# A change to a kernel

A Trainium2 kernel in raw Bass. Each change is traced through the code before it is run; then its result is given, and at the end why.

## The inputs

From the reference program:

~~~python
kernel_name = 'mk_decoder_preln_d1_seqx_r4_3ccc3a'
~~~

The reference program's inputs, by name, type and shape:

~~~text
x: float32 [16, 128, 1024]
ctx_4096: float32 [16, 128, 1024]
L0_attn_w_q_down: float32 [1024, 384]
L0_attn_w_q_up_nope: float32 [384, 4096]
L0_attn_w_q_up_rope: float32 [384, 2048]
L0_attn_w_kv_down: float32 [1024, 128]
L0_attn_w_k_rope: float32 [1024, 64]
L0_attn_w_uk: float32 [4096, 128]
L0_attn_w_uv: float32 [4096, 128]
L0_attn_w_out: float32 [4096, 1024]
L0_ffn_k0: bool [1024, 1024]
L0_ffn_s0: float32 []
L0_ffn_k1: bool [1024, 1024]
L0_ffn_s1: float32 []
L0_ffn_k2: bool [1024, 1024]
L0_ffn_s2: float32 []
~~~

## The kernel

This version passes the check below. Parts that the changes do not touch are left out, as marked.

~~~python
from contextlib import ExitStack
import numpy as np
import concourse.bass as bass
from concourse import mybir
F32 = mybir.dt.float32
F32R = mybir.dt.float32r
U8 = mybir.dt.uint8
I32 = mybir.dt.int32
ACT = mybir.ActivationFunctionType
ALU = mybir.AluOpType
AX_X = mybir.AxisListType.X
P = 128
BATCHES, SEQ, D = 16, 128, 1024
TOKENS = BATCHES * SEQ
KT = D // P
HEADS, QL, KVL, DN, DR, DV = 32, 384, 128, 128, 64, 128
# ... lines 17 to 20 left out
PAIR = 2
# ... lines 22 to 25 left out
CPG = CHUNKS // GROUPS
# ... lines 27 to 32 left out
KEYS, UNUSED = 2 * QT * CH, 2 * QT * CH + CH
KV_HI, KV_LO = UNUSED + CH, UNUSED + 2 * CH
KR_HI, KR_LO = UNUSED + 3 * CH, UNUSED + 4 * CH
PACK = KR_LO + CH
def as_f32(ap):
    return ap.bitcast(F32)
def three_passes(pe, out, w_hi, w_lo, x_hi, x_lo, first, last):
    pe.matmul(out, w_hi, x_hi, start=first, stop=False)
    pe.matmul(out, w_hi, x_lo, start=False, stop=False)
    return pe.matmul(out, w_lo, x_hi, start=False, stop=last)
def decoder(nc, a, scratch, out_d):
# ... lines 44 to 46 left out
    STEPS, UNITS, ROPES = 8, 4, CPG
# ... lines 48 to 53 left out
    UK, ITEM_A, ITEM_B = QL, QL + KVL, DV + D
# ... lines 55 to 87 left out
    with ctx:
# ... lines 89 to 91 left out
        def at(offset, name, shape, dt=F32):
            return nc.alloc_sbuf_tensor_at(name, shape, dt, offset=first_byte + offset)
        def home(offset, name, shape, dt=F32):
            return at(HOME + offset, name, shape, dt)
        ident, mask, cos, sin = (at(TABLES + 512 * i, name, [P, SEQ]) for i, name in enumerate(
            ("at_ident", "at_mask", "at_cos", "at_sin")))
        row_stats = at(TABLES + 2560, "at_row_stats", [P, 3, 2, PARTS])
        nmax, sums, rsum = ([row_stats[:, j, i] for i in range(2)] for j in range(3))
        limits = at(TABLES + 2656, "at_limits", [P, 8])
        eps, power = limits[:, 0:1], limits[:, 4:8]
        tok = home(0, "at_tok", [P, CPG, PACK], F32R)
# ... lines 103 to 113 left out
        pT_hi = home(161792, "at_pT_hi", [P, CH], F32R)
        pT_lo = home(163840, "at_pT_lo", [P, CH], F32R)
# ... lines 116 to 120 left out
        uv_hi = at(TABLES + 2048, "ab_uv_hi", [P, DV], F32R)
# ... lines 122 to 177 left out
        turned, value = bank("at_turned"), bank("at_value")
        outb = [bank(f"at_out{i}") for i in range(2)]
        down = [score[:, 2 * i:2 * i + 2].rearrange("p a b s -> p (a b s)") for i in range(2)] + [
            turned[:], value[:], outb[0][:]]
        prep_turned = outb[1]
        cr_turned, cr_out = qbank, [turned, value]
        cr_score, cr_pT = score[:, 0, 0], score[:, 2, 0]
        cr_out_last = down[0]
        ff_turned, ff_lin, ff_out = outb, qbank, [turned, value]
# ... lines 187 to 215 left out
        turn_ready, pT_hi_done, pT_lo_done = sem("at_turn_ready"), sem("at_pT_hi_done"), sem("at_pT_lo_done")
        value_ready, val_hi_done, val_lo_done = (sem(f"at_{n}") for n in ("value_ready", "val_hi_done", "val_lo_done"))
# ... lines 218 to 275 left out
        NORMS = list(NORMS_IN_LAST.values()) + [n for b in range(BATCHES) for n in NORMS_IN_CROSS.get(b, ())]
# ... lines 277 to 306 left out
        def opens(m, s, step=0):
            return isinstance(m, int) and (m, s) == (0, step)
        def absorbed(kind, s):
            if kind == "full":
                return ABSORB.get(s)
            return ABSORB[s] if kind == "switch" and s == 0 else None
        def group_of(kind, s):
            return 1 if kind in ("later", "last") or (kind == "switch" and s >= STEPS) else 0
        @block.sync
        def _(sp):
# ... lines 317 to 334 left out
            def load_tokens(c, lo, hi, done):
                sp.dma_start(as_f32(tok[:, c, lo:hi]), tok_d[c][:, lo:hi]).then_inc(done[c], 16)
# ... lines 337 to 372 left out
            def preparation():
# ... lines 374 to 399 left out
                def store_queries(i):
                    sp.wait_ge(tok_lo, 4 * i + QT)
                    sp.dma_start(tok_d[i][:, 0:KEYS], as_f32(tok[:, i, 0:KEYS])).then_inc(cq_out[i], 16)
                def store_keys(i):
# ... lines 404 to 408 left out
                    sp.dma_start(tok_d[i][:, KV_HI:PACK], as_f32(tok[:, i, KV_HI:PACK])).then_inc(key_out[i], 16)
# ... lines 410 to 455 left out
            def full_quad(q):
# ... lines 457 to 465 left out
                if isinstance(q, int):
# ... lines 467 to 481 left out
            def switch_quad(m):
# ... lines 483 to 499 left out
                load_tokens(0, KV_HI, KR_HI, kv_in)
# ... lines 501 to 516 left out
                load_tokens(1, KV_HI, KR_HI, kv_in)
# ... lines 518 to 612 left out
            for t in range(BPC):
                for n, (lo, hi) in enumerate(COLUMNS if t < BPC - 1 else LAST_COLUMNS):
                    cols = slice(lo, hi)
                    sp.wait_ge(ff_summed, 2 * (BPC * c + t) + n + 1)
                    sp.dma_start(out_chunks[c][:, t, cols], ff_x[c % 2][:, t, cols]).then_inc(y_out[c % 2], 16)
# ... lines 618 to 620 left out
        def _(pe):
# ... lines 622 to 644 left out
            def project(i, m, k):
# ... lines 646 to 653 left out
                if m == 0 and s < 2:
                    cols = slice(0, P)
                    pe.wait_ge(prep_turn_hi, hi_at["x", s] + 1)
                    pe.matmul(down[0], w_hi[:, k, cols], x_hi, start=k == 0, stop=False)
                    pe.matmul(down[0], w_lo[:, k, cols], x_hi, start=False, stop=False)
                    pe.wait_ge(prep_turn_taken, lo_at["x", s] + 1)
                    ins = pe.matmul(down[0], w_hi[:, k, cols], x_lo, start=False, stop=False)
                elif m < 4:
                    cols = slice(m * P, (m + 1) * P)
                    ins = three_passes(pe, down[m], w_hi[:, k, cols], w_lo[:, k, cols], x_hi, x_lo,
# ... lines 664 to 666 left out
                        pe.wait_ge(w_lo_done, 2 * (0, 1, 2, 3, 4, 6).index(k) + 2)
                    both = w_hi[:, k, 4 * P:5 * P]
                    pe.matmul(down[m], both, x_hi, start=k == 0, stop=False)
                    ins = pe.matmul(down[m], both, x_lo, start=False, stop=k == KT - 1)
                if k == KT - 1:
                    ins.then_inc(down_ready, 1)
                elif m == 4:
                    ins.then_inc(tile_used, 1)
            def absorb_pair(i, use, taken):
                for h in range(2):
                    if not (isinstance(taken, int) and taken + h <= 0):
                        pe.wait_ge(q_taken, taken + h)
                    at = h * ITEM_A
                    for k in range(QT):
                        ins = pe.matmul(qbank[(use + h) % 2][:, k * P:(k + 1) * P],
                                        ring[i][:, at + k * P:at + (k + 1) * P],
                                        ring[i][:, at + UK:at + UK + KVL], start=True, stop=True)
                    ins.then_inc(ab_mm, 1)
            def absorb_head(i, use, taken):
                for n in range(2):
                    pe.wait_ge(q_taken, taken + n)
                    pe.matmul(qbank[(use + n) % 2][:], ring[i][:, 0:DV], ring[i][:, DV + n * CH:DV + (n + 1) * CH],
                              start=True, stop=True).then_inc(ab_mm, 1)
            def absorb_half(m, s, n, i, use, taken):
                pe.wait_ge(w_lo_done, cuts(m, s, n))
                pe.wait_ge(q_taken, taken)
                low = ring_low[i]
                three_passes(pe, qbank[use % 2][:], uv_hi[:], low[:, 0:DV], proj_hi[:],
                             low[:, DV + n * CH:DV + (n + 1) * CH], True, True).then_inc(ab_mm, 1)
            def latent(u, h, use, taken):
                pair, c = place(2 * u)
                pe.wait_ge(q_taken, taken)
                for k in range(QT):
                    cols = slice(h * QL + k * P, h * QL + (k + 1) * P)
                    ins = three_passes(pe, qbank[use % 2][:], wabs[pair][:, 0, cols], wabs[pair][:, 1, cols],
                                       tok[:, c, CQ_HI + k * CH:CQ_HI + (k + 1) * CH],
                                       tok[:, c, CQ_LO + k * CH:CQ_LO + (k + 1) * CH], k == 0, k == QT - 1)
                ins.then_inc(ql_mm, 1)
            def rope_half(c, half, use, taken):
                pe.wait_ge(q_taken, taken)
                for k in range(QT):
                    cols = slice((2 * k + half) * P, (2 * k + half + 1) * P)
                    ins = three_passes(pe, qbank[use % 2][:], wqr[:, 0, cols], wqr[:, 1, cols],
                                       tok[:, c, CQ_HI + k * CH:CQ_HI + (k + 1) * CH],
                                       tok[:, c, CQ_LO + k * CH:CQ_LO + (k + 1) * CH], k == 0, k == QT - 1)
                ins.then_inc(rope_mm, 1)
            def rope(c, use, taken):
                for half in range(2):
                    rope_half(c, half, use + half, taken + half)
            def scores(m, s, group, taken):
                pair, c = place(s)
                u = s // 2
                if not (isinstance(m, int) and STEPS * m + s == 0):
                    pe.wait_ge(score_taken, STEPS * m + s)
                pe.wait_ge(q_taken, taken)
                if s % UNITS == 0:
                    if group:
                        pe.wait_ge(key_in[c], 2 * 16)
                    pe.wait_ge(qrope_in[c], 64 * (m + s // STEPS + 1))
                if s == UNITS and not group:
                    pe.wait_ge(kr_lo, N)
                    pe.wait_ge(tok_lo, 4 * N)
                keys = compressed[c]
                rope_keys = tok[:, c, KR_HI:KR_HI + 2 * CH].rearrange("p (part t) -> p part t", part=2)
                for bl in range(2):
                    cols = batch_cols(s, bl)
                    for h in range(PAIR):
                        j = bl * PAIR + h
                        pe.matmul(score[:, j], qrope[c][:, pair * PAIR + h, cols], rope_keys[:, :, cols],
                                  start=True, stop=False)
                        ins = pe.matmul(score[:, j, 0], qlat[u % 2][:, h, cols], keys[:, cols], start=False, stop=True)
                ins.then_inc(score_ready, 1)
            def turn(m, s):
                pe.wait_ge(probs_ready, STEPS * m + s + 1)
                for j in range(PARTS):
                    ins = pe.transpose(turned[:, j * SEQ:(j + 1) * SEQ], probs[s % 2][:, j, :], ident[:])
                ins.then_inc(turn_ready, 1)
            def values(m, s, group):
                _, c = place(s)
                if group:
# ... lines 747 to 759 stand in the diff
                for n in range(2):
                    pe.wait_ge(added, 4 * (STEPS * m + s) + 2 * bl + n + 1)
                    for h in range(PAIR):
                        at = slice((bl * PAIR + h) * SEQ, (bl * PAIR + h + 1) * SEQ)
                        cols = slice(h * D + n * CH, h * D + (n + 1) * CH)
                        ins = three_passes(pe, outb[n][:], val_hi[s % 2][:, at], val_lo[s % 2][:, at],
                                           wvo[pair][:, 0, cols], wvo[pair][:, 1, cols],
                                           h == 0, h == PAIR - 1)
                    ins.then_inc(out_ready, 1)
            def preparation():
                pe.wait_ge(eps_set, 1)
                for n in (CH, CH, CH // 2):
                    pe.matmul(qbank[1][:, 0:n], kv_raw[:, 0:P], kv_raw[:, 0:n], start=True, stop=True)
                first = USES_PREPARED
                for i in range(N):
                    for k in range(KT if i < N - 1 else KT - 2):
                        for m in range(5):
                            project(i, m, k)
                            if i and (k, m) == VALUES_BEHIND[i]:
                                turn_kv(i - 1)
                            if m == MEANS_BEHIND[i] and k == SPREAD_AT[i]:
                                spread_means(i)
                            if m == RDEVS_BEHIND[i] and k == SPREAD_AT[i]:
                                spread_rdevs(i)
                        if beside := BESIDE.get((i, k)):
                            what, n = beside
                            if what == "A":
                                pe.wait_ge(ring_in[n], 16)
                                absorb_pair(n, 2 * n, 2 * n - 1)
                            elif what == "B":
                                pe.wait_ge(ring_in[n], 32)
                                absorb_head(n, 4 + 2 * n, 3 + 2 * n)
                            elif what == "rope":
                                pe.wait_ge(wqr_lo, 1)
                                pe.wait_ge(tok_lo, 4 * (N - 2) + QT)
                                rope(0, first, first - 1)
                            else:
                                latent(n // 2, n % 2, first + 2 + n, first + 1 + n)
                for m in range(5):
                    for k in (KT - 2, KT - 1):
                        project(N - 1, m, k)
            def opening():
                first = USES_PREPARED
                pe.wait_ge(down_taken, taken(N - 1, 1))
                pe.wait_ge(tok_lo, 4 * (N - 1))
                pe.wait_ge(kr_lo, N - 1)
                scores(0, 0, 0, first + 4)
                latent(1, 0, first + 4, first + 3)
                latent(1, 1, first + 5, first + 4)
                scores(0, 1, 0, first + 4)
                pe.wait_ge(down_taken, taken(N - 1, 4))
                turn(0, 0)
                pe.wait_ge(tok_lo, 4 * (N - 1) + QT)
                rope_half(1, 0, first + 6, first + 5)
                rope_half(1, 1, first + 7, first + 6)
                turn_kv(N - 1)
                values(0, 0, 0)
                pe.wait_ge(ring_in[0], 48)
                absorb_head(0, first + 8, first + 7)
            def slot(m, s, end, kind, first):
                use = USE[kind]
                if s + 1 < end:
                    turn(m, s + 1)
# ... lines 823 to 828 stand in the diff
                elif s in (0, 2):
                    pe.wait_ge(wvo_in[pair], 16 * (m - QUADS + 1))
                output(m, s, 0)
                u = s // 2 + 2
                if u < end // 2:
                    taken = use[s] - 1
                    if kind in ("switch", "later") and u >= UNITS and s % 2 == 0:
                        pe.wait_ge(wabs_in[place(2 * u)[0]], 16 * (m - QUADS + 2))
# ... lines 837 to 845 stand in the diff
                    absorb_half(m, s, 0, (AHEAD + part[3]) % 2, use[s] + 1, first + use[s])
                output(m, s, 1)
                if s in ROPE_AT and end > STEPS:
                    if kind == "full":
                        pe.wait_ge(wqr_lo, m + 2)
                    else:
                        pe.wait_ge(wqr_in, 16 * (m - QUADS + 2))
                        if kind == "switch":
                            pe.wait_ge(cq_in[ROPE_AT[s]], 16)
                    rope(ROPE_AT[s], use[s] + 1, first + use[s])
                if part:
                    what, _, _, at = part
                    i, bank_use = (AHEAD + at) % 2, use[s] + 1
                    if what == "A":
                        pe.wait_ge(ring_in[i], 16 * (ITEMS // 2 * m + (AHEAD + at) // 2 + 1))
                        absorb_pair(i, bank_use, first + bank_use - 1)
                    else:
                        absorb_half(m, s, 1, i, bank_use + 1, first + bank_use)
            def cross_turn(b):
                pe.wait_ge(cr_hn_ready, b + 1)
                if b == 0:
                    pe.wait_ge(q_taken, first_use_later(LAST) + len(USE["last"]))
                for half in range(2):
                    if b:
                        pe.wait_ge(cr_turn_taken, 2 * b - 1 + half)
                    for j in range(4):
                        k = half * 4 + j
                        ins = pe.transpose(cr_turned[half][:, j * P:(j + 1) * P], cr_hn[b % 2][:, k * P:(k + 1) * P],
                                           ident[:])
                    ins.then_inc(cr_turn_ready, 1)
            def cross_scores(b):
                pe.wait_ge(cr_key_in[b % 4], 16 * (b // 4 + 1))
                for k in range(KT):
                    if k % 4 == 0:
                        pe.wait_ge(cr_turn_taken, 2 * b + k // 4 + 1)
                    ins = pe.matmul(cr_score, cr_qT[b % 2][:, k, :], cr_ctx[b % 4][:, D + k * P:D + (k + 1) * P],
                                    start=k == 0, stop=k == KT - 1)
                ins.then_inc(cr_score_ready, 1)
            def cross_probs(b):
                pe.wait_ge(cr_exp_ready, b + 1)
                if b:
                    pe.wait_ge(cr_pT_taken, b)
                pe.transpose(cr_pT, cr_probs[b % 2][:], ident[:]).then_inc(cr_pT_ready, 1)
            def cross_output(b, n):
                pe.wait_ge(cr_pT_taken, b + 1)
                if n == 0:
                    pe.wait_ge(cr_value_in[b % 4], 16 * (b // 4 + 1))
                if b and (b, n) != (BATCHES - 1, 1):
                    pe.wait_ge(cr_summed, 2 * (b - 1) + n + 1)
                pe.matmul(cr_out_last if (b, n) == (BATCHES - 1, 1) else cr_out[n][:], cr_weights[b % 2][:], cr_ctx[b % 4][:, n * CH:(n + 1) * CH],
                          start=True, stop=True).then_inc(cr_out_ready, 1)
            def feed_turn(c, t, half):
                pe.wait_ge(ff_hn_ready, BPC * c + t + 1)
                if c == 0 and t == 0:
                    pe.wait_ge(added, 4 * ALL_STEPS + 2)
                if t:
                    pe.wait_ge(ff_turn_lo, 2 * BPC * c + 2 * (t - 1) + half + 1)
                for j in range(4):
                    k = half * 4 + j
                    ins = pe.transpose(ff_turned[half][:, j * P:(j + 1) * P], normed(c, t)[:, k * P:(k + 1) * P], ident[:])
                ins.then_inc(ff_turn_ready, 1)
            def cross():
                for b in range(BATCHES):
                    cross_scores(b)
                    if b + 2 < BATCHES:
                        cross_turn(b + 2)
                    if b == BATCHES - 2:
                        for half in range(2):
                            feed_turn(0, b - FIRST_TILE, half)
                    if b:
                        cross_output(b - 1, 0)
                    if b == BATCHES - 1:
                        for half in range(2):
                            feed_turn(0, b - FIRST_TILE, half)
                    cross_probs(b)
                    if b:
                        cross_output(b - 1, 1)
                    if FIRST_TILE <= b < BATCHES - 2:
                        for half in range(2):
                            feed_turn(0, b - FIRST_TILE, half)
# ... lines 926 to 994 left out
        def _(act):
# ... lines 996 to 1024 left out
            def query(i, m):
                act.wait_ge(scaled, 5 * i + m + 1)
                act.activation(tok[:, i % CPG, CQ_HI + m * CH:CQ_HI + (m + 1) * CH], out_of(i, m)[:],
# ... lines 1028 to 1039 left out
            def rope_keys(i):
                act.wait_ge(rot_ready, i + 1)
                act.activation(tok[0:DR, i % CPG, KR_HI:KR_HI + CH], rot_of(i)[:], ACT.Copy)
                act.activation(tok[DR:P, i % CPG, KR_HI:KR_HI + CH], rot_of(i)[:], ACT.Copy).then_inc(kr_hi, 1)
            def kv_values(i):
                act.wait_ge(prep_turn_ready, turn_at["kv", i] + 1)
                act.activation(tok[:, i % CPG, KV_HI:KV_HI + CH], prep_turned[:], ACT.Copy).then_inc(prep_turn_hi, 1)
# ... lines 1047 to 1051 left out
            def take_head(h, use, part):
                for n in range(2):
                    at = h % 2 * D + n * CH
                    act.wait_ge(ab_mm, part + n + 1)
                    act.activation(wvo[h // 2][:, 0, at:at + CH], qbank[(use + n) % 2][:], ACT.Copy).then_inc(ab_hi, 1)
# ... lines 1057 to 1064 left out
            def rope(m, c, moved):
                at = ROPES * m + c
                if moved is not None:
                    act.wait_ge(parts_out[1 - c], moved)
                for half in range(2):
                    act.wait_ge(rope_sum, 2 * at + half + 1)
# ... lines 1071 to 1078 left out
            def turn(m, s):
                act.wait_ge(turn_ready, STEPS * m + s + 1)
                act.activation(pT_hi[:], turned[:], ACT.Copy).then_inc(pT_hi_done, 1)
            def values(m, s):
                act.wait_ge(value_ready, STEPS * m + s + 1)
                act.activation(val_hi[s % 2][:], value[:], ACT.Copy).then_inc(val_hi_done, 1)
# ... lines 1085 to 1141 left out
            def opening():
# ... lines 1143 to 1150 left out
                values(0, 0)
                take_head(2, first + 8, 8)
                rope(0, 1, 16)
            def slot(m, s, end, kind, first):
                use = USE[kind]
                if s + 1 < end:
                    turn(m, s + 1)
                part = absorbed(kind, s)
                if part:
                    what, h, ahead, at = part
                    i, count = (AHEAD + at) % 2, 2 * (AHEAD + ITEMS * m + at)
                if part and what == "B":
                    act.wait_ge(ring_in[i], 16 * (ITEMS // 2 * m + (AHEAD + at) // 2 + 1))
# ... lines 1164 to 1166 left out
                if s + 2 < end:
                    exps(m, s + 2)
                if s // 2 + 2 < end // 2:
                    latent(m, s // 2 + 2, s % 2, use[s])
                if s + 1 < end:
                    values(m, s + 1)
# ... lines 1173 to 1176 left out
                if s - 1 in ROPE_AT and end > STEPS:
# ... lines 1178 to 1189 left out
                if s == 0 and kind == "full":
# ... lines 1191 to 1280 left out
        def _(pool):
# ... lines 1282 to 1295 left out
            def query(i, m):
                c = i % CPG
                pool.wait_ge(tok_hi, 4 * i + m + 1)
                pool.tensor_tensor(tok[:, c, CQ_LO + m * CH:CQ_LO + (m + 1) * CH], out_of(i, m)[:],
                                   as_f32(tok[:, c, CQ_HI + m * CH:CQ_HI + (m + 1) * CH]),
# ... lines 1301 to 1304 left out
            def rope_keys_low(i):
                c = i % CPG
                pool.wait_ge(kr_hi, i + 1)
                pool.tensor_tensor(tok[0:DR, c, KR_LO:KR_LO + CH], rot_of(i)[:],
                                   as_f32(tok[0:DR, c, KR_HI:KR_HI + CH]), ALU.subtract).then_inc(kr_lo, 1)
            def cut_half(m, s, n, i):
# ... lines 1311 to 1314 left out
                cols = slice(DV + n * CH, DV + (n + 1) * CH)
                pool.tensor_tensor(low[:, cols], ring[i][:, cols], as_f32(proj_hi[:]), ALU.subtract).then_inc(w_lo_done, 1)
# ... lines 1317 to 1329 left out
            def rope_low(m, c):
                at = ROPES * m + c
                for half in range(2):
                    pool.wait_ge(rope_hi, 2 * at + half + 1)
# ... lines 1334 to 1357 left out
            def slot(m, s, end, kind, first):
                finish = s - 1 in ROPE_AT and end > STEPS
                part = absorbed(kind, s)
# ... lines 1361 to 1363 left out
                if finish:
                    rope_sums(first + USE[kind][s - 1] + 3)
# ... lines 1366 to 1369 left out
                if s + 2 < end and not opens(m, s):
# ... lines 1371 to 1376 left out
                if s == 0 and kind == "full":
                    cut_rope(m + 1)
            for c in range(CPG):
                ins = pool.memset(as_f32(tok[DR:P, c, KR_LO:KR_LO + CH]), 0.0)
# ... lines 1381 to 1433 left out
        def _(dve):
# ... lines 1435 to 1479 left out
            def query(i, m):
                c = i % CPG
                dve.wait_ge(tok_hi, 4 * i + m + 1)
                dve.tensor_tensor(tok[:, c, CQ_LO + m * CH:CQ_LO + (m + 1) * CH], out_of(i, m)[:],
                                  as_f32(tok[:, c, CQ_HI + m * CH:CQ_HI + (m + 1) * CH]),
# ... lines 1485 to 1508 left out
            def kv_values(i):
                c = i % CPG
                dve.wait_ge(prep_turn_hi, hi_at["kv", i] + 1)
                dve.tensor_tensor(tok[:, c, KV_LO:KV_LO + CH], prep_turned[:],
                                  as_f32(tok[:, c, KV_HI:KV_HI + CH]), ALU.subtract).then_inc(prep_turn_taken, 1)
            def take_pair(p, use, part):
                for h in range(2):
                    cols = slice(h * QL, (h + 1) * QL)
                    dve.wait_ge(ab_hi, part + h + 1)
                    dve.tensor_tensor(wabs[p][:, 1, cols], qbank[(use + h) % 2][:, 0:QL], as_f32(wabs[p][:, 0, cols]),
                                      ALU.subtract).then_inc(q_taken, 1)
            def take_head(h, use, part):
                for n in range(2):
                    cols = slice(h % 2 * D + n * CH, h % 2 * D + (n + 1) * CH)
                    dve.wait_ge(ab_hi, part + n + 1)
                    dve.tensor_tensor(wvo[h // 2][:, 1, cols], qbank[(use + n) % 2][:], as_f32(wvo[h // 2][:, 0, cols]),
# ... lines 1525 to 1563 left out
            def turn(m, s):
                dve.wait_ge(pT_hi_done, STEPS * m + s + 1)
                dve.tensor_tensor(pT_lo[:], turned[:], as_f32(pT_hi[:]), ALU.subtract).then_inc(pT_lo_done, 1)
            def values(m, s):
                dve.wait_ge(val_hi_done, STEPS * m + s + 1)
                dve.tensor_tensor(val_lo[s % 2][:], value[:], as_f32(val_hi[s % 2][:]),
                                  ALU.subtract).then_inc(val_lo_done, 1)
            def add(m, s, bl, n, g):
# ... lines 1572 to 1574 left out
                at = acc[:, BPC * c + 2 * (s % 2) + bl, n * CH:(n + 1) * CH]
                dve.wait_ge(out_ready, 4 * (STEPS * m + s) + 2 * bl + n + 1)
                dve.tensor_tensor(at, outb[n][:], at, ALU.add).then_inc(added, 1)
# ... lines 1578 to 1622 left out
            def opening():
# ... lines 1624 to 1636 left out
                values(0, 0)
                kv_values(N - 1)
                dve.wait_ge(val_lo_done, 1)
# ... lines 1640 to 1643 left out
            def slot(m, s, end, kind, first):
                use = USE[kind]
                g = group_of(kind, s)
                if s + 1 < end:
                    turn(m, s + 1)
                if s + 2 < end:
# ... lines 1650 to 1655 left out
                if end == STEPS and s in MOMENTS_IN_STEPS:
# ... lines 1657 to 1659 left out
                if s + 2 < end:
                    recip(m, s + 2)
                add(m, s, 0, 1, g)
                if s // 2 + 2 < end // 2:
                    latent(m, s // 2 + 2, s % 2, use[s])
                if s + 1 < end:
                    values(m, s + 1)
# ... lines 1667 to 1670 left out
                if s in ROPE_AT and end > STEPS:
                    c = ROPE_AT[s]
                    rope(m + 1, c, use[s] + 1, 2 * (ROPES * (m + 1) + c))
                if part := absorbed(kind, s):
                    what, h, _, at = part
                    count = 2 * (AHEAD + ITEMS * m + at)
# ... lines 1677 to 1702 left out
            def cross_add(b):
                dve.wait_ge(cr_rtotal_ready, b + 1)
                for n in range(2):
                    cols = slice(n * CH, (n + 1) * CH)
# ... lines 1707 to 1711 left out
                    dve.scalar_tensor_tensor(out=x2_of(b)[:, cols], in0=of, scalar=cr_rtotal[:, b:b + 1],
                                             in1=x1_of(b)[:, cols], op0=ALU.mult, op1=ALU.add).then_inc(cr_summed, 1)
# ... lines 1714 to 1738 left out
            def feed_turn(c, t, half):
                cols = slice(t * P, (t + 1) * P)
                dve.wait_ge(ff_turn_hi, 2 * BPC * c + 2 * t + half + 1)
                dve.tensor_tensor(act_lo[c % 2][half][:, :, cols], ff_turned[half][:].rearrange("p (k s) -> p k s", k=4),
                                  as_f32(act_hi[c % 2][half][:, :, cols]), ALU.subtract).then_inc(ff_turn_lo, 1)
# ... lines 1744 to 1778 left out
            def feed():
                for c in range(CHUNKS):
# ... lines 1781 to 1784 left out
                    for t in range(BPC):
                        last = (c, t) == (CHUNKS - 1, BPC - 1)
                        for n, (lo, hi) in enumerate(LAST_COLUMNS if last else COLUMNS):
                            at = ff_x[c % 2][:, t, lo:hi]
                            dve.wait_ge(ff_out_ready, 2 * BPC * c + 2 * t + n + 1)
                            dve.scalar_tensor_tensor(out=at, in0=ff_out[n % 2][:, 0:hi - lo], scalar=scale[:, 2:3],
                                                     in1=at, op0=ALU.mult, op1=ALU.add).then_inc(ff_summed, 1)
# ... lines 1792 to 1804 left out
def build(nc, a, out):
    def scratch(name, shape):
        return nc.dram_tensor(name, shape, F32, kind="Internal").ap()
# ... lines 1808 to 1830 left out
def kernel(x, ctx_4096, L0_attn_w_q_down, L0_attn_w_q_up_nope, L0_attn_w_q_up_rope, L0_attn_w_kv_down,
# ... lines 1832 to 1857 left out
    a = {name: nc.dram_tensor(f"in_{name}", v.shape, mybir.dt.from_np(v.dtype), kind="ExternalInput").ap()
         for name, v in arrays.items()}
    out = nc.dram_tensor("out", [TOKENS, D], F32, kind="ExternalOutput").ap()
# ... lines 1861 to 1863 left out
~~~

## The check

Each version is built for the chip and then run in the instruction-level simulator with its race detector on. The run must end, and the outputs must be finite and agree with the reference within bounds. A version can fail by a data race, a semaphore race, a deadlock, NaN or inf, wrong values, a read of memory that it has not written, or a refusal by the build. The simulator fills memory that was never written with NaN and refuses most reads of bytes that still belong to an earlier tile.

## Change 1, to the kernel above

~~~diff
--- before.py
+++ after.py
@@ -747,13 +747,16 @@
                     pe.wait_ge(kv_in[c], 16)
                 elif s == UNITS:
                     pe.wait_ge(prep_turn_taken, lo_at["kv", N - 1] + 1)
-                pe.wait_ge(pT_lo_done, STEPS * m + s + 1)
                 for bl in range(2):
                     cols = batch_cols(s, bl)
                     at = slice(bl * PAIR * SEQ, (bl + 1) * PAIR * SEQ)
-                    ins = three_passes(pe, value[:, at], tok[:, c, KV_HI + cols.start:KV_HI + cols.stop],
-                                       tok[:, c, KV_LO + cols.start:KV_LO + cols.stop],
-                                       pT_hi[:, at], pT_lo[:, at], True, True)
+                    kv_hi = tok[:, c, KV_HI + cols.start:KV_HI + cols.stop]
+                    pe.wait_ge(pT_hi_done, STEPS * m + s + 1)
+                    pe.matmul(value[:, at], kv_hi, pT_hi[:, at], start=True, stop=False)
+                    pe.matmul(value[:, at], tok[:, c, KV_LO + cols.start:KV_LO + cols.stop], pT_hi[:, at],
+                              start=False, stop=False)
+                    pe.wait_ge(pT_lo_done, STEPS * m + s + 1)
+                    ins = pe.matmul(value[:, at], kv_hi, pT_lo[:, at], start=False, stop=True)
                 ins.then_inc(value_ready, 1)
             def output(m, s, bl):
                 pair, _ = place(s)
@@ -823,6 +826,8 @@
                 if s + 2 < end:
                     t = s + 2
                     scores(m, t, group_of(kind, t), first - AFTER[kind] if t < 4 else first + use[2 * (t // 2) - 3] + 1)
+                if s + 1 < end:
+                    values(m, s + 1, group_of(kind, s + 1))
                 pair, _ = place(s)
                 if kind in ("full", "switch"):
                     pe.wait_ge(q_taken, first + (use[0] + 3 if pair else -3))
@@ -837,9 +842,7 @@
                         if kind == "switch":
                             pe.wait_ge(cq_in[place(2 * u)[1]], 16)
                     latent(u, s % 2, use[s], first + taken)
-                if s + 1 < end:
-                    values(m, s + 1, group_of(kind, s + 1))
-                else:
+                if s + 1 == end:
                     cross_turn(1)
                 part = absorbed(kind, s)
                 if part and part[0] == "B":
~~~

### Trace

1. The diff, hunk by hunk.
 - Hunk 1, `values`: the single `pe.wait_ge(pT_lo_done, ...)` in front of all matmuls goes. Each `bl` now waits `pT_hi_done`, issues hi·hi and lo·hi, waits `pT_lo_done`, then issues hi·lo. It touches PSUM bank `value`, SBUF `pT_hi`, `pT_lo` and `tok`, and semaphores `pT_hi_done`, `pT_lo_done`, `value_ready`.
 - Hunk 2, PE `slot`: `values(m, s + 1, ...)` now follows `scores(m, s + 2)` and precedes the `wvo` waits and `output(m, s, 0)`.
 - Hunk 3: the old call after `latent` goes; `cross_turn(1)` stays for `s + 1 == end`.

2. Arithmetic and operands of hunk 1. `three_passes` issued w_hi·x_hi, w_hi·x_lo, w_lo·x_hi. The new order is kv_hi·pT_hi (start), kv_lo·pT_hi, kv_hi·pT_lo (stop). These are the same three products over the same columns `at`. The two `bl` groups share one bank, but bl=0 ends before the `start=True` of bl=1, so clearing the bank's has_written bits loses no sum. The first matmul still clears and the last carries `value_ready`. Names, shapes and operand memories are unchanged.

3. Are `pT_hi` and `pT_lo` written before they are read? ACT writes `pT_hi` and then does `.then_inc(pT_hi_done, 1)`; count `STEPS*m+s+1` matches step s. DVE waits `pT_hi_done` and increments `pT_lo_done` with the same count. Each matmul stands behind the wait for the operand that it reads. Closed.

4. Can `pT_hi` or `turned` be overwritten too early? ACT's `turn` for step s+2 waits `turn_ready`, which PE raises in slot s+1, after `values(s+1)`. The Trainium skill's TensorE page says that matmuls start and complete in program order, so that increment follows the reads. `turned` itself is rewritten by PE `turn(s+2)`, after `values(s+1)` has waited for `pT_lo_done` of s+1. Closed.

5. Who reads bank `value` after step s, and what frees it before step s+1 writes? The readers are ACT `act.activation(val_hi[s % 2][:], value[:], ACT.Copy)` and DVE `dve.tensor_tensor(val_lo[s % 2][:], value[:], as_f32(val_hi[s % 2][:]), ...)`. The DVE read comes last, since it waits `val_hi_done`. Its own increment is `val_lo_done`. `values` on PE never waits `val_lo_done`, so protection must come indirectly.

6. Protection in the old code. `values(s+1)` first waited `pT_lo_done >= s+2`. DVE produces that in DVE `slot(s)`, first call `turn(m, s + 1)`, behind `values(m, s)` of DVE `slot(s-1)` on one strict FIFO queue. In addition `output(m, s, 0)` came first, waiting `added >= 4s+1`. The final count `4 * ALL_STEPS + 2` in `feed_turn` shows two early increments, so 4s+1 means that 4s-1 adds have run, up to (s-1, 1, 0). The code of that add is in left-out lines after `values` in DVE `slot`. Both protections came before the first write.

7. Protection in the new code, for the first matmul of bl=0, which writes `value` with `start=True`. It stands behind `pT_hi_done >= s+2` only. With m=0, s=1: `values(0, 2)` waits `pT_hi_done >= 3`. That increment is ACT's, from `turn(0, 2)` in ACT `slot(1)`, after ACT `values(0, 1)` in ACT `slot(0)`. So ACT's read of `value` is ordered. DVE's is not, by this wait: ACT `turn` waits only `turn_ready`, which PE raises after `probs_ready`.

8. Does `probs_ready` carry DVE's read? Steps are normalised ahead: DVE calls `recip(m, s + 2)` in slot s, before `add(m, s, 0, 1, g)` and before `values(m, s + 1)`. For step 2 that is `recip(0, 2)` in DVE `slot(0)`, ahead of DVE `values(0, 1)`. The producing lines of `probs` are left out, but the visible DVE input to them comes before the read in question, so this gives no order.

9. Does `scores(m, s + 2)`, issued just before, carry it? With s=4, t=6, `taken` is `first + use[3] + 1`, the count for `latent` of slot 3. In DVE `slot(3)`, `latent(...)` stands before `values(m, 4)`. With s=5, t=7, the index is again `use[3]`, earlier still than slot 4, where DVE's `values(m, 5)` sits. `score_taken` at `STEPS*m+t` counts earlier scores taken, and ACT's `exps` for t-1 is issued in slot s-1 before ACT `values(m, s)`. None of these follows DVE's `val_lo` of step s.

10. Does the tail of PE `slot(s-1)` carry it? `output(m, s-1, 1)` waits at most `added >= 4(s-1)+2+1+1 = 4s`, meaning 4s-2 adds, the last being (s-1, 0, 1). In DVE `slot(s-1)` that is `add(m, s, 0, 1, g)` with its s one lower, placed before `values`. So it is satisfied while DVE's read of `value` is still to come. `rope` and `absorb` waits on `q_taken` exist only in some slots; kinds "later" and "last" have no absorption, because `absorbed` returns None there. Those slots are not covered by them.

11. The old position, behind `output(m, s, 0)`, would have carried it through `added`; hunk 2 takes that away. The `pT_lo_done` wait that would also have carried it now stands behind two matmuls. Both guards are lost together. PE can thus clear and rewrite columns 0:256 of `value` while DVE subtracts from that bank for `val_lo[s % 2]`. It is also one bank and quadrant accessed by TensorE and VectorE at once, which the Trainium skill's PSUM page calls a PSUM_COLLISION, with no arbitration.

12. Remaining places. Is there a cycle? `values(s+1)` needs ACT and DVE `turn(s+1)`, the first calls of their slots; those need slot s-1 finished, whose PE producers were already issued. No cycle is visible. `val_hi[(s+1) % 2]` is rewritten after `value_ready` of s+1, which PE raises after `output(s-1, 1)`, its last reader. Closed. `cross_turn(1)` keeps its condition.

13. Weighing. Arithmetic, counts and progress hold. The unordered pair is PE's first `start=True` matmul of `values(s+1)` against DVE's read of `value` for step s. Left-out ACT lines 1173 to 1176 could add a wait, but nothing printed orders the pair. In slots without absorption or rope the race stands. The forecast is a data race on the `value` bank, met before any wrong value reaches an output.

Verdict before the run: it fails with a data race (chance of passing: 12 in 100).

### Result

The version failed with a data race.

~~~text
PsumBankConflict: PSUM bank conflict (core 0): PE WRITE(at_value) and the earlier DVE READ(at_value) both use PSUM bank 5, partitions 0-31, and nothing orders them: the earlier instruction is DVE instruction #169 and engine PE is only synchronized with DVE instructions through #168.
Prior Instruction I-9680 : DVE TensorTensor wait:S[at_val_hi_done]>=1 out=[dt.float32r@at_val_lo0_74_set:[[512, 128], [1, 512]]] in=[dt.float32@at_value_set:[[512, 128], [1, 512]], dt.float32@at_val_hi0_72_set:[[512, 128], [1, 512]]] op=AluOpType.subtract  update:S[at_val_lo_done]++1
Current Instruction I-1545 :  PE Matmult wait:S[at_pT_hi_done]>=2 out=[dt.float32@at_value_set:[[512, 128], [1, 256]]] in=[dt.float32r@at_pT_hi_70_set:[[512, 128], [1, 256]], dt.float32r@at_tok_55_set+4352:[[12288, 128], [1, 128]]] start_tensor_calc=True stop_tensor_calc=False tile_size=(128, 128) tile_position=(0, 0) 
~~~

## Trying a fix

Steps 5 to 7 and 11 found this. DVE instruction #169 is the step 0 subtract reading `at_value` and raising `at_val_lo_done`. PE I-1545 is the first matmul of `values(0, 1)`, behind only `at_pT_hi_done` >= 2, so PE has reached just #168. The repair must supply `val_lo_done >= STEPS * m + s`.

~~~diff
--- before.py
+++ after.py
@@ -748,4 +748,6 @@
                 elif s == UNITS:
                     pe.wait_ge(prep_turn_taken, lo_at["kv", N - 1] + 1)
+                if not (isinstance(m, int) and STEPS * m + s == 0):
+                    pe.wait_ge(val_lo_done, STEPS * m + s)
                 for bl in range(2):
                     cols = batch_cols(s, bl)
~~~

The DVE increment for step s-1 brings `val_lo_done` to `STEPS * m + s`, and it follows the ACT read through `val_hi_done`, so both readers finish before the bank is rewritten. That increment needs only PE work of earlier slots, so no cycle is visible. The remaining risk is a left-out SP wait or reload that relied on `value_ready` following `output(m, s, 0)` or `latent`. The printed counts favour a pass. Chance of passing: 85 in 100.

The patched version passed the check.

The pass confirms that the wait on `val_lo_done` orders the pair. It cures the fault and keeps both early matmuls and the moved call, giving up only PE's overlap with DVE's previous `value` read; the patched version was not run on a chip. "The repair must supply" is too strong: `pT_lo_done` in front would also order it. "Needs only PE work of earlier slots" rests partly on left-out DVE lines. No run tested a hunk alone.

## Why change 1 failed

The rule is on the Trainium skill's PSUM page: TensorE writing while VectorE reads the same bank and quadrant raises PSUM_COLLISION and gives wrong data. Before the change, the `pT_lo_done` wait in front protected these lines, because DVE raises it for step 1 in `turn(0, 1)`, behind `values(0, 0)` on its FIFO queue. An overlapping run on a chip would be harmed; not run.

The trace in hindsight. Steps 7 and 11 decided it. The recounts hold: 4s+1 less two is 4s-1 adds, 4(s-1)+2+1+1 is 4s, and the `use` index is 3 for t=6 and t=7.

Step 6 infers two early `added` increments whose lines are left out, and the place of the third add is left out too; step 11's "would have carried it through `added`" rests on both. Step 6 also stops at the n=0 wait: the old call followed the n=1 wait too, `added >= 4s+2`, which counts 4s adds. At s=0 neither count leaves a real add, so the early increments' position would decide. Step 9 tested only t=6 and t=7; for t<4 the count uses `AFTER`, left out. Step 8 leans on the unseen `probs` producer, and step 9 on the unseen source of `score_taken`. The failing run settles steps 8 and 9 for the pair of steps 0 and 1: neither wait ordered it. The first kernel's pass supports step 6: `output(m, s, 0)` reads `val_lo[s % 2]`, which the same DVE subtract writes, and in slot 0 the waits printed between `scores` and that read are only those on `wvo_in`, `q_taken` and `added`. No run shown here tests the `added` waits alone. For DVE's read of `value`, the patched version does not depend on them, since its own wait orders that read.

To carry over. When a wait is moved behind some matmuls, or a block is moved ahead of another's waits, list every reader of each PSUM bank and quadrant that the matmuls now issued earlier write, and find for each one a wait that follows that read; a wait on the new operand may cover only one of the engines.
